# Rescheduling the hand-over from attention to the second FFN, with small reorderings of vector work in the opening FFN tile and at each batch boundary

A Trainium2 kernel in raw Bass, reviewed for correctness before it was run.

## The reference

~~~python
import numpy as np
import jax
import jax.numpy as jnp
def _softmax(x, axis=-1):
    return jax.nn.softmax(x, axis=axis)
def _gelu(x):
    return jax.nn.gelu(x, approximate=True)
def _silu(x):
    return jax.nn.silu(x)
def _sigmoid(x):
    return jax.nn.sigmoid(x)
def _layernorm(x, axis=-1, eps=1e-05):
    m = jnp.mean(x, axis=axis, keepdims=True)
    v = jnp.var(x, axis=axis, keepdims=True)
    return (x - m) / jnp.sqrt(v + eps)
def _scatter_add(tgt, idx, src, axis=0):
    return tgt.at[idx].add(src)
def _segment_sum(src, seg, n):
    return jax.ops.segment_sum(src, seg, n)
kernel_name = 'mk_macaron_d1_jaxref_r8_12f43a'
def setup_inputs(seed: int=0):
    np.random.seed(seed)
    _w = jnp.asarray
    def _L0_attn_setup():
        import jax, jax.numpy as jnp
        import numpy as np
        def _rope_cos_sin(m, d, dtype=jnp.float32):
            i = jnp.arange(d // 2, dtype=dtype)
            theta = jnp.power(jnp.asarray(10000.0, dtype), -2.0 * (i - 1.0) / d)
            pos = jnp.arange(m, dtype=dtype)
            ang = pos[:, None] * theta[None, :]
            return (jnp.cos(ang), jnp.sin(ang))
        def _rotate(t, cos, sin):
            te = t[..., 0::2]
            to = t[..., 1::2]
            re = te * cos + to * sin
            ro = -te * sin + to * cos
            return jnp.stack((re, ro), axis=-1).reshape(t.shape)
        key = jax.random.key(seed)
        k1, k2, k3, k4 = jax.random.split(key, 4)
        b, m, d = (4, 256, 128)
        scale = 1.0 / np.sqrt(d)
        return {'x': jax.random.normal(k1, (b, m, d), dtype=jnp.float32), 'w_q': jax.random.normal(k2, (d, d), dtype=jnp.float32) * scale, 'w_k': jax.random.normal(k3, (d, d), dtype=jnp.float32) * scale, 'w_v': jax.random.normal(k4, (d, d), dtype=jnp.float32) * scale}
    _L0_attn_in = _L0_attn_setup()
    def _L0_ffn_setup():
        import jax, jax.numpy as jnp
        import numpy as np
        from jax import lax
        DIM = 128
        INTER = 64
        N_EXPERTS = 16
        TOPK = 4
        ROUTE_SCALE = 2.5
        VOCAB = 4000
        def _silu_and_mul(gu):
            gate, up = jnp.split(gu, 2, axis=-1)
            return jax.nn.silu(gate) * up
        key = jax.random.key(seed)
        ks = jax.random.split(key, 8)
        x = jax.random.normal(ks[0], (2, 64, DIM), dtype=jnp.float32)
        input_ids = jax.random.randint(ks[1], (2, 64), 0, VOCAB)
        s = 0.02
        gate_w = jax.random.normal(ks[2], (N_EXPERTS, DIM), dtype=jnp.float32) * s
        gate_b = jax.random.normal(ks[3], (N_EXPERTS,), dtype=jnp.float32) * s
        w13 = jax.random.normal(ks[4], (N_EXPERTS, 2 * INTER, DIM), dtype=jnp.float32) * s
        w2 = jax.random.normal(ks[5], (N_EXPERTS, DIM, INTER), dtype=jnp.float32) * s
        w13_s = jax.random.normal(ks[6], (2 * INTER, DIM), dtype=jnp.float32) * s
        w2_s = jax.random.normal(ks[7], (DIM, INTER), dtype=jnp.float32) * s
        return {'x': x, 'input_ids': input_ids, 'gate_w': gate_w, 'gate_b': gate_b, 'w13': w13, 'w2': w2, 'w13_s': w13_s, 'w2_s': w2_s}
    _L0_ffn_in = _L0_ffn_setup()
    _d = {'L0_attn_x': _L0_attn_in['x'], 'L0_attn_w_q': _L0_attn_in['w_q'], 'L0_attn_w_k': _L0_attn_in['w_k'], 'L0_attn_w_v': _L0_attn_in['w_v'], 'L0_ffn_input_ids': _L0_ffn_in['input_ids'], 'L0_ffn_gate_w': _L0_ffn_in['gate_w'], 'L0_ffn_gate_b': _L0_ffn_in['gate_b'], 'L0_ffn_w13': _L0_ffn_in['w13'], 'L0_ffn_w2': _L0_ffn_in['w2'], 'L0_ffn_w13_s': _L0_ffn_in['w13_s'], 'L0_ffn_w2_s': _L0_ffn_in['w2_s']}
    _x0 = _d['L0_attn_x']
    _d['L0_attn_x'] = jax.random.normal(jax.random.fold_in(jax.random.key(seed), 1), (8, 1024, 128), dtype=_x0.dtype)
    del _x0
    return _d
def reference(L0_attn_x, L0_attn_w_q, L0_attn_w_k, L0_attn_w_v, L0_ffn_input_ids, L0_ffn_gate_w, L0_ffn_gate_b, L0_ffn_w13, L0_ffn_w2, L0_ffn_w13_s, L0_ffn_w2_s):
    def _L0_attn_ref(x, w_q, w_k, w_v):
        import jax, jax.numpy as jnp
        import numpy as np
        def _rope_cos_sin(m, d, dtype=jnp.float32):
            i = jnp.arange(d // 2, dtype=dtype)
            theta = jnp.power(jnp.asarray(10000.0, dtype), -2.0 * (i - 1.0) / d)
            pos = jnp.arange(m, dtype=dtype)
            ang = pos[:, None] * theta[None, :]
            return (jnp.cos(ang), jnp.sin(ang))
        def _rotate(t, cos, sin):
            te = t[..., 0::2]
            to = t[..., 1::2]
            re = te * cos + to * sin
            ro = -te * sin + to * cos
            return jnp.stack((re, ro), axis=-1).reshape(t.shape)
        b, m, d = x.shape
        q = jnp.einsum('bmd,ed->bme', x, w_q)
        k = jnp.einsum('bmd,ed->bme', x, w_k)
        v = jnp.einsum('bmd,ed->bme', x, w_v)
        cos, sin = _rope_cos_sin(m, d, x.dtype)
        q_rot = _rotate(q, cos, sin)
        k_rot = _rotate(k, cos, sin)
        scores = jnp.einsum('bqd,bkd->bqk', q_rot, k_rot) / jnp.sqrt(jnp.asarray(d, x.dtype))
        causal = jnp.tril(jnp.ones((m, m), dtype=bool))
        scores = jnp.where(causal[None], scores, jnp.asarray(-jnp.inf, scores.dtype))
        attn = jax.nn.softmax(scores, axis=-1)
        return jnp.einsum('bqk,bkd->bqd', attn, v)
    def _L0_ffn_ref(x, input_ids, gate_w, gate_b, w13, w2, w13_s, w2_s):
        import jax, jax.numpy as jnp
        import numpy as np
        from jax import lax
        DIM = 128
        INTER = 64
        N_EXPERTS = 16
        TOPK = 4
        ROUTE_SCALE = 2.5
        VOCAB = 4000
        def _silu_and_mul(gu):
            gate, up = jnp.split(gu, 2, axis=-1)
            return jax.nn.silu(gate) * up
        B, S, D = x.shape
        xt = x.reshape(-1, D)
        T = xt.shape[0]
        scores = jax.nn.sigmoid(xt.astype(jnp.float32) @ gate_w.T)
        biased = scores + gate_b
        _, idx = lax.top_k(biased, TOPK)
        w = jnp.take_along_axis(scores, idx, axis=-1)
        w = w / jnp.sum(w, axis=-1, keepdims=True)
        w = w * ROUTE_SCALE
        comb = jnp.zeros((T, N_EXPERTS), jnp.float32)
        comb = comb.at[jnp.arange(T)[:, None], idx].add(w)
        comb = comb.astype(x.dtype)
        def expert_body(y, args):
            w13_e, w2_e, c_e = args
            h = _silu_and_mul(xt @ w13_e.T)
            return (y + c_e[:, None] * (h @ w2_e.T), None)
        y, _ = lax.scan(expert_body, jnp.zeros_like(xt), (w13, w2, comb.T))
        y = y + _silu_and_mul(xt @ w13_s.T) @ w2_s.T
        return y.astype(x.dtype).reshape(B, S, D)
    x = L0_attn_x
    x = x + 0.5 * _L0_ffn_ref(_layernorm(x, axis=-1), L0_ffn_input_ids, L0_ffn_gate_w, L0_ffn_gate_b, L0_ffn_w13, L0_ffn_w2, L0_ffn_w13_s, L0_ffn_w2_s)
    x = x + _L0_attn_ref(_layernorm(x, axis=-1), L0_attn_w_q, L0_attn_w_k, L0_attn_w_v)
    x = x + 0.5 * _L0_ffn_ref(_layernorm(x, axis=-1), L0_ffn_input_ids, L0_ffn_gate_w, L0_ffn_gate_b, L0_ffn_w13, L0_ffn_w2, L0_ffn_w13_s, L0_ffn_w2_s)
    return x
_drawn_inputs = setup_inputs
def setup_inputs(seed=0):
    import zlib
    import numpy as np
    out = dict(_drawn_inputs(seed))
    spreads = {}
    factors = {'L0_ffn_gate_w': 8.0,
     'L0_ffn_gate_b': 8.0,
     'L0_ffn_w13': 8.0,
     'L0_ffn_w2': 8.0,
     'L0_ffn_w13_s': 8.0,
     'L0_ffn_w2_s': 8.0}
    for name, (base, spread) in spreads.items():
        noise = np.random.default_rng([zlib.crc32(name.encode()), seed]).standard_normal(out[name].shape)
        drawn = base * np.exp(spread * noise) if base else spread * noise
        out[name] = jnp.asarray(drawn.astype(out[name].dtype))
    for name, factor in factors.items():
        out[name] = (out[name] * factor).astype(out[name].dtype)
    return out
~~~

## The kernel before

This version passed the check below.

Parts that the change does not touch are left out, as marked.

~~~python
from contextlib import ExitStack
import numpy as np
import concourse.bass as bass
from concourse import mybir
P = 128
B, M, D = 8, 1024, 128
INTER, NEXP, TOPK = 64, 16, 4
ROUTE_SCALE = 2.5
EPS = 1e-5
TILE = 512
NB = TILE // P
TILES = B * M // TILE
PAIRS = NEXP * INTER // P
UNITS = PAIRS + 1
QB = M // P
SCORE_SCALE = float(1.0 / np.sqrt(np.float32(D)))
MASKED = -3.0e38
SENTINEL, TAKEN = -3.0e38, 3.0e38
TINY = 1.0e-30
ROUTE = 13
PT_CHUNKS = 12
RING = 4
TURNS = TILES // RING
F32 = mybir.dt.float32
F32R = mybir.dt.float32r
ALU = mybir.AluOpType
ACT = mybir.ActivationFunctionType
AX_X = mybir.AxisListType.X
G_BANK, U_BANK, YT_BANK, Y_BANK, T_BANK = (0, 1), (2, 3), 4, (5, 6), 7
PT_BANK, O_BANK, M_BANK = 4, 6, (5, 7)
SPREAD_BANK = 4, 5, 4, 4
START_U_BANK = 2, 3, 6
STEP_ITEMS = [[("xnT", 0), ("xnT", 1)], [("qk", 0), ("qk", 1)], [("v", 0), ("v", 1)], [("qk", 2), ("v", 2)],
              [("qk", 3), ("probT", 4)], [("probT", 5)], [("probT", 6), ("v", 3)], [("probT", 7)]]
SLOTS = [item for step in STEP_ITEMS for item in step]
HI_STEP = {3: 0, 4: 1, 6: 2, 7: 3}
TURNED = 2
XS_BANK = 5, 3
PACK_BANK = 1
LAST_BANK = 5, 7
FIRST_ITEMS = [[("qk", 0), ("xnT", 1)], [], [("qk", 1)], [], [], [("v", 0)], [("qk", 2)], [], []]
FIRST_BANK = {("xnT", 0): 7, ("qk", 0): 4, ("xnT", 1): 7, ("qk", 1): 7, ("v", 0): 7, ("qk", 2): 5, ("v", 1): 7,
              ("qk", 3): 5, ("v", 2): 7, ("v", 3): 3}
FIRST_SIN, FIRST_ADD = {2: 0, 4: 1}, {3: 0, 5: 1}
FIRST_HI = {5: 0, 7: 1}
FIRST_XN = [[], [], [0, 1], [2], [3, 4], [5], [6], [7], []]
XNT_STEP = 6
# ... lines 48 to 53 left out
QK = 4
ROPE_BUFS = 2
LAG = 3
ROPE_TILES = range(4, 10)
COMB_PAIRS = (0, 1), (1, 2), (2, 4), (4, 6), (6, PAIRS)
SPREAD = 4
SWAP_GROUP = 3
EVEN_ROWS = 4,
ON_DVE = 2
AHEAD = 3
WARM = 16, 5, 12, 10
G = P // NB
TURN_DMAS = 16 * NB
ROW_DMAS = 16 * NB
TURN_AHEAD = 4
ROOT_D = float(np.sqrt(np.float32(D)))
MEAN_SCALE, DEV_SCALE = -1.0 / (D * ROOT_D), 1.0 / ROOT_D
def macaron(nc, x, x_t, w13T, w2T, wqkvT, gwT, gate_b, ident_d, mask_d, cos_d, sin_d, comb_d, x1_d, x1_rows,
            x2_d, stat_d, out_t):
    x_v = x.rearrange("b (n p) d -> p (b n) d", p=P)
    with ExitStack() as ctx:
        def sb(name, shape, dt=F32):
            return ctx.enter_context(nc.sbuf_tensor(name, shape, dt))
        def sem(name):
            return ctx.enter_context(nc.semaphore(name))
        bank = ctx.enter_context(nc.psum_tensor("bank", [P, 8, 512], F32))
        X = sb("X", [P, (B + 1) * QB, D])
# ... lines 81 to 490 left out
        def _(pool):
# ... lines 492 to 620 left out
            def attn_pack(b):
# ... lines 622 to 628 left out
                nc.gpsimd.tensor_tensor(pack[:, :, 1, :], by_half(var_eps[:]), by_half(neg_half[:]),
                                        ALU.pow).then_inc(a_rstd_done, 1)
            def attn_center(b, n):
                pool.wait_ge(a_xT_loaded, 16 * (b - TURNED + 1))
                pool.wait_ge(a_rows_loaded[n], 16 * (b - TURNED + 1))
# ... lines 634 to 638 left out
                else:
                    xt = by_block(xt)
                    mean, xc = [t.rearrange("p (n a r) -> p n a r", a=NB, n=NB) for t in (mean, xc)]
                nc.gpsimd.tensor_tensor(xc, xt, mean, ALU.add).then_inc(a_xc_done, 1)
            def rope_sin(b, n):
                s, w, t = n % ROPE_BUFS, qk_part(n), qk_cols(n)
                pool.wait_ge(qk_swapped[s], 32 * (QK // ROPE_BUFS * b + n // ROPE_BUFS + 1))
                wait(pool, rot_done, QK * b + n - ROPE_BUFS + 1)
                nc.gpsimd.tensor_tensor(rope_s[s][:], qk_x[s], sin[:, w, t], ALU.mult).then_inc(rope_s_done, 1)
            def rope_add(b, n):
                s = n % ROPE_BUFS
                pool.wait_ge(rope_c_done, QK * b + n + 1)
                pool.wait_ge(rope_s_done, QK * b + n + 1)
                wait(pool, qkT_l_done, QK * b + n - ROPE_BUFS + 1)
                nc.gpsimd.tensor_tensor(rot[s][:], rope_c[s][:], rope_s[s][:], ALU.add).then_inc(rot_done, 1)
            def rope_low(b, p, n):
                pool.wait_ge(qkT_h_done, QK * b + n + 1)
                low_half(qkT_l[p][:, qk_part(n), qk_cols(n)], rot[n % ROPE_BUFS][:], qkT_h[p][:, qk_part(n), qk_cols(n)],
                         qkT_l_done)
            def attn_prep(b, p, center=True, ahead=True):
                rope_sin(b, 0)
                rope_add(b, 0)
                rope_sin(b, 1)
                rope_add(b, 1)
                rope_low(b, p, 0)
                rope_low(b, p, 1)
                if center:
                    attn_center(b + 1, 0)
                rope_sin(b, 2)
                rope_add(b, 2)
                rope_sin(b, 3)
                rope_add(b, 3)
                if center:
                    attn_center(b + 1, 1)
                if ahead:
                    attn_pack(b + 2)
                rope_low(b, p, 2)
                rope_low(b, p, 3)
            ffn(0)
            for n in range(2, QK):
                rope_sin(0, n)
                rope_add(0, n)
            attn_pack(TURNED)
            for n in range(2, QK):
                rope_low(0, 0, n)
            with pool.Fori(0, B // 2 - 2) as k:
                attn_prep(2 * k + 1, 1)
                attn_prep(2 * k + 2, 0)
            attn_prep(B - 3, 1)
            attn_prep(B - 2, 0)
            attn_prep(B - 1, 1, False, False)
            attn_center(B, 0)
            attn_center(B, 1)
            ffn(TILES)
        @block.scalar
        def _(act):
            def copy(dst, src):
                return nc.scalar.activation(dst, src, ACT.Copy)
            def ffn_xn(T, Tx, n):
                if n == 0:
                    act.wait_ge(neg_shift_done, opening_count(T) - 1)
                    act.wait_ge(xnT_ready, opening_count(T) - 1)
                at = NB * (T % 2) + n
                ins = nc.scalar.activation(xn[:, n, :], X[:, NB * Tx + n, :], ACT.Identity, bias=neg_shift[:, at:at + 1],
                                           scale=rstd[:, at:at + 1])
                if n == NB - 1:
                    ins.then_inc(xn_done, 1)
            def opening_xh(T, q):
                act.wait_ge(xnT_ready, opening_count(T))
                copy(xh[q][:], bank[:, T_BANK, :]).then_inc(xh_done, 1)
            def ffn_xh(T, q, base):
                act.wait_ge(gate_ready, UNITS * (T - 1))
                act.wait_ge(xs_done, scaled_count(T, base))
                copy(xh[q][:], bank[:, T_BANK, :]).then_inc(xh_done, 1)
            def ffn_means(T, Tx, q, part, base):
                act.wait_ge(mv_done, ln_count(T - 1, base))
                for n in (2 * part, 2 * part + 1):
                    x = row_block(Tx, n) if base else raw_block(Tx, n)
                    ins = nc.scalar.activation(unused[:, n, :, :], x, ACT.Identity, scale=MEAN_SCALE, accum_out=mv[:, NB * q + n, 0:1])
                if part:
                    ins.then_inc(means_done, 1)
            def ffn_vars(T, Tx, q, part, base):
                act.wait_ge(means_done, means_count(T, base))
                for n in (2 * part, 2 * part + 1):
                    x = row_block(Tx, n) if base else raw_block(Tx, n)
                    ins = nc.scalar.activation(unused[:, n, :, :], x, ACT.Square, bias=mv[:, NB * q + n, 0:1], scale=DEV_SCALE,
                                               accum_out=mv[:, NB * q + n, 1:2])
                if part:
# ... lines 727 to 825 left out
            def ffn(base):
# ... lines 827 to 860 left out
                T = base + TILES - 1
# ... lines 862 to 883 left out
            def attn_xh(b, n):
                act.wait_ge(a_xs_done, 2 * (b - TURNED) + n + 1)
                if isinstance(b, int) and b == B:
                    copy(xh[n][:], bank[:, LAST_BANK[n], :]).then_inc(xh_done, 1)
                else:
                    copy(xh_half[n][:], bank[:, XS_BANK[n], :]).then_inc(a_xh_done, 1)
            def attn_packT(b):
                act.wait_ge(a_pack_ready, b + 1)
                wait(act, a_stat_written, 16 * b)
                copy(packT[:], bank[0:4 * NB, PACK_BANK, 0:P]).then_inc(a_packT_done, 1)
            def attn_hi(n, b, p):
                act.wait_ge(rot_done, QK * b + n + 1)
                copy(qkT_h[p][:, qk_part(n), qk_cols(n)], rot[n % ROPE_BUFS][:]).then_inc(qkT_h_done, 1)
            def attn_exp(b, p, i):
                s, w = i % 2, (i + 1) * P
                act.wait_ge(negmax_done, QB * b + i + 1)
                if i >= 2:
                    act.wait_ge(probT_ready, PT_CHUNKS * b + chunk_index(i - 2, 1) + 1)
                else:
                    wait(act, probT_ready, PT_CHUNKS * (b - 1) + chunk_index(QB - 2 + i, 1) + 1)
                out = prob[s][:, 0:w]
                if i in EVEN_ROWS:
                    out = out.rearrange("p (a c) -> p a c", a=2)
                nc.scalar.activation(out, score_row(s, i), ACT.Exp, bias=negmax[s][:], scale=-1.0,
                                     accum_out=rowsum[p][:, i:i + 1]).then_inc(exp_done, 1)
            def attn_probT(b, i, c, last):
                s, m = i % 2, chunk_index(i, c)
                blocks = min(4, i + 1 - 4 * c)
                act.wait_ge(probT_ready, PT_CHUNKS * b + m + 1)
                if isinstance(b, int) and b == 0 and i == NB and c:
                    act.wait_ge(turn_written, turned_count(TILES - 2))
                if c == 0 and i >= 2:
                    act.wait_ge(pv_ready, QB * b + i - 1)
                elif c == 0:
                    wait(act, pv_ready, QB * (b - 1) + QB - 1 + i)
                copy(probT[s][:, 4 * c:4 * c + blocks, :].rearrange("p a c -> p (a c)"),
                     bank[:, probT_bank(i, c, last), 0:blocks * P]).then_inc(probT_done, 1)
            def ffn_prep(i):
                T = TILES
                if i == 2:
                    attn_xh(B, 0)
                elif i == 4:
                    ffn_exp_neg(T)
                elif i == 7:
                    attn_xh(B, 1)
                    nc.scalar.activation(table[:, 1:2], X[:, B * QB, 0:1], ACT.Silu)
            def attn_batch(b, p, first=False, last=False, ahead=True):
                for i in range(QB):
                    before, after = ([], []) if last else step_items(i)
                    if i == 0 and not first:
                        before, after = [], []
                    if i >= 1:
                        attn_probT(b, i, 0, last)
                    for item in before:
                        attn_item(item, b + 1, 1 - p)
                    if i == 0:
                        if not first and not last:
                            attn_xh(b + 1, 0)
                        attn_probT(b, i, 0, last)
                    if i == 2 and not first and not last:
                        attn_xh(b + 1, 1)
                    if i >= NB:
                        attn_probT(b, i, 1, last)
                    if i + 1 < QB:
                        attn_exp(b, p, i + 1)
                    elif not last:
                        attn_exp(b + 1, 1 - p, 0)
                    for item in after:
                        attn_item(item, b + 1, 1 - p)
                    if first and i in (0, 1):
                        attn_hi(i + 2, 0, 0)
                    if ahead and i == 1:
                        attn_packT(b)
                    if i in HI_STEP and not last:
                        attn_hi(HI_STEP[i], b + 1, 1 - p)
                    if last:
                        ffn_prep(i)
            ffn(0)
# ... lines 962 to 970 left out
        def _(dve):
# ... lines 972 to 981 left out
            def ln_apply(blocks, first_block, done, at=0):
# ... lines 983 to 985 left out
                ins.then_inc(done, 1)
            def ffn_xl(T, q, m=T_BANK):
                dve.wait_ge(xh_done, T + 1)
                nc.vector.tensor_tensor(xl[q][:], bank[:, m, :], xh[q][:].bitcast(F32),
                                        ALU.subtract).then_inc(xl_done, 1)
            def ffn_scale(T, base):
                dve.wait_ge(xc_done, scaled_count(T, base))
                dve.wait_ge(combT_done, T)
                nc.vector.tensor_tensor(bank[:, T_BANK, :], xc, rows[:, 1, :], ALU.mult).then_inc(xs_done, 1)
            def ffn_logits_turn(T, base):
                if base and T == base:
                    dve.wait_ge(logitsT_ready, T + 1)
# ... lines 998 to 1000 left out
                else:
                    dve.wait_ge(logitsT_copied, logitsT_count(T, base))
                    nc.vector.transpose(logits[:], logitsT[:]).then_inc(logits_ready, 1)
            def ffn_logit0(T):
                dve.wait_ge(logits_ready, T + 1)
                nc.vector.reduce_sum(logit0, logits[:].rearrange("p (n a e) -> p n e a", n=NB, a=2),
# ... lines 1007 to 1010 left out
            def ffn_logit(T):
                dve.wait_ge(route_step, ROUTE * T + 2)
                nc.vector.scalar_tensor_tensor(logit[:], away0[:], -2 * TINY, logit0, ALU.add, ALU.add).then_inc(route_step, 1)
            def ffn_denominator(T):
                dve.wait_ge(gsilu_done, T + 1)
                nc.vector.tensor_scalar_add(logit[:], gsilu, 1.0).then_inc(route_step, 3)
            def ffn_sigmoid(T):
                dve.wait_ge(route_step, ROUTE * T + 4)
                nc.vector.reciprocal(score, logit[:]).then_inc(route_step, 1)
# ... lines 1020 to 1022 left out
            def ffn_score(T):
                dve.wait_ge(gsilu_done, T + 1)
                dve.wait_ge(route_step, ROUTE * T + 4)
                nc.vector.tensor_tensor(score, gsilu, rlogit[:], ALU.mult).then_inc(route_step, 1)
            def ffn_bias(T):
                dve.wait_ge(route_step, ROUTE * T + 5)
                nc.vector.tensor_tensor(biased[:, :, 0:NEXP], score,
                                        gb[:].rearrange("p (a e) -> p a e", a=1).to_broadcast([P, NB, NEXP]),
                                        ALU.add).then_inc(route_step, 1)
            def ffn_biased(T):
                dve.wait_ge(route_step, ROUTE * T + 6)
            def ffn_max(T):
                for n in range(NB):
                    ins = nc.vector.max(top8[:, n, :], biased[:, n, 0:NEXP])
                ins.then_inc(route_step, 1)
            def ffn_take(T):
                dve.wait_ge(route_step, ROUTE * T + 7)
                nc.vector.tensor_copy(take[:, :, 0:TOPK], top8[:, :, 0:TOPK]).then_inc(route_step, 1)
            def ffn_taken(T):
                dve.wait_ge(route_step, ROUTE * T + 8)
            def ffn_mark(T):
                for n in range(NB):
                    ins = nc.vector.match_replace(marked[:, n, :], take[:, n, :], biased[:, n, :], TAKEN)
# ... lines 1046 to 1056 left out
            def ffn_comb(T):
                dve.wait_ge(route_step, ROUTE * T + 12)
                wait(dve, combT_done, T)
                nc.vector.scalar_tensor_tensor(comb[:, :, 0:NEXP], wsel, ROUTE_SCALE,
                                               rsum[:].rearrange("p (n e) -> p n e", e=1).to_broadcast([P, NB, NEXP]),
                                               ALU.mult, ALU.mult).then_inc(route_step, 1)
            def ffn_combT(T, q, ahead, base):
                dve.wait_ge(route_step, ROUTE * (T + 1))
                if ahead:
# ... lines 1066 to 1092 left out
            def end_hs():
                for a in range(2):
                    dve.wait_ge(end_silu, a + 1)
                    G = end_G(a)
# ... lines 1097 to 1144 left out
            def ffn_tile(base, turn, c, first_batch=None):
# ... lines 1146 to 1153 left out
                if start:
                    for j in range(2):
                        ffn_weighted(T, q, j)
                        ffn_h(T, q, j)
                    ffn_xl(N, 1 - q)
                    dve.wait_ge(x_loaded[3], 16)
                    ffn_stats(L, Lx, 1 - q)
                    ffn_weighted(T, q, 2)
                    ffn_stats_wait(L)
                    dve.wait_ge(var_done, 1)
                    dve.wait_ge(neg_mean_done, 1)
                    ffn_mv(L, 1 - q)
                    ffn_h(T, q, 2)
                    ffn_logits_turn(N, base)
                    ffn_logit0(N)
                    ffn_away0(N)
                    ffn_logit(N)
                    ffn_weighted(T, q, 3)
                    ffn_recip(N)
                    ffn_h(T, q, 3)
                    ffn_score(N)
                    ffn_bias(N)
                    ffn_biased(N)
                    ffn_max(N)
                    ffn_take(N)
                    ffn_taken(N)
                    ffn_weighted(T, q, 4)
                    ffn_mark(N)
                    ffn_h(T, q, 4)
                    ffn_weights(N)
                    for j in range(5, PAIRS):
                        ffn_weighted(T, q, j)
                        if j == 5:
                            ffn_combT(N, 1 - q, True, base)
                        ffn_h(T, q, j)
                    ffn_scale(T + 2, base)
                    ffn_h(T, q, PAIRS)
                    ffn_xl(T + 2, q)
                    return
                if last:
                    for j in range(PAIRS):
                        ffn_weighted(T, q, j)
                        ffn_h(T, q, j)
                        if j == 4:
                            residual(T - 1, back)
                        if j == 5 and not base:
                            ffn_turn(T - 1, back)
                        if first_batch == 1:
                            attn_start(j)
                    if base:
                        end_hs()
                        ffn_h_lo(T, q, PAIRS - 1, h_lo_end)
                        end_los()
                        return
                    ffn_h(T, q, PAIRS)
                    ffn_h_lo(T, q, PAIRS - 1, h_lo_done)
                    ffn_h_lo(T, q, PAIRS, h_lo_done)
                    return
                late = 1 if first else 0
                for j in range(PAIRS):
                    step = j - late
                    ffn_weighted(T, q, j)
                    if j == 0 and first_batch == 0:
                        attn_ln(0, 2)
                    if step == 1:
                        ffn_logit0(N)
                    elif step == 2:
                        ffn_recip(N)
                    elif step == 3:
                        ffn_take(N)
                        ffn_taken(N)
                        ffn_mark(N)
                    elif step == 4:
                        ffn_rsum(N)
# ... lines 1228 to 1231 left out
                    if step == 0:
                        ffn_logits_turn(N, base)
                    elif step == 1:
                        ffn_away0(N)
                        ffn_logit(N)
                    elif step == 2:
                        ffn_score(N)
                        ffn_bias(N)
                        ffn_biased(N)
                        ffn_max(N)
                    elif step == 3:
                        ffn_wsel(N)
                        ffn_wsum(N)
                    elif step == 4:
                        ffn_combT(N, 1 - q, t + 3 < TILES, base)
                    if j == NB + 1 and not first:
                        residual(T - 1, back)
# ... lines 1249 to 1258 left out
                if t + 2 < TILES:
                    ffn_xl(T + 2, q)
                if base and t + TURN_AHEAD < TILES:
                    turn_x2(t + TURN_AHEAD, turned[q])
# ... lines 1263 to 1270 left out
            def ffn_start():
# ... lines 1272 to 1283 left out
                ffn_mv(1, 1)
                ffn_xl(0, 0)
                dve.wait_ge(x_loaded[2], 16)
                ffn_stats(2, 2, 0)
# ... lines 1288 to 1290 left out
                ffn_mv(2, 0)
                ffn_logits_turn(0, 0)
                ffn_logit0(0)
                ffn_away0(0)
                ffn_logit(0)
                ffn_recip(0)
                dve.wait_ge(consts_set, 8)
                ffn_score(0)
                ffn_bias(0)
                ffn_top4(0)
                ffn_wsel(0)
                ffn_wsum(0)
# ... lines 1303 to 1305 left out
                ffn_comb(0)
                ffn_combT(0, 0, True, 0)
            def comb_spread(j):
                dve.wait_ge(route_step, ROUTE - 1)
# ... lines 1310 to 1315 left out
                ins.then_inc(spread_set, 1)
            def ffn_top4(T):
                ffn_biased(T)
                ffn_max(T)
                ffn_take(T)
                ffn_taken(T)
                ffn_mark(T)
            def ffn_weights(T):
                ffn_wsel(T)
                ffn_wsum(T)
# ... lines 1326 to 1347 left out
            def attn_item(item, b, p, prologue=False):
# ... lines 1349 to 1360 left out
                elif kind == "v":
                    dve.wait_ge(v_ready, QK * b + n + 1)
                    nc.vector.reduce_sum(v[p][:, 2 * n:2 * n + 2, :],
                                         bank[:, m, :].rearrange("p (n a d) -> p n d a", n=2, a=2), AX_X).then_inc(v_done, 1)
            def attn_scale(b, n):
                dve.wait_ge(a_xc_done, 2 * (b - TURNED) + n + 1)
                m = XS_BANK[n]
                xs, xc, root = bank[:, m, :], a_xc[n], a_rows[n][:, 1, :]
                if isinstance(b, int) and b == B:
                    if n == 0:
                        dve.wait_ge(probT_done, PT_CHUNKS * (B - 1))
                    xs, root = bank[:, LAST_BANK[n], :], by_group(root)
                    xs, xc = [t.rearrange("p (a n r) -> p a n r", a=NB, n=NB) for t in (xs, xc)]
                elif n == 0:
                    dve.wait_ge(v_done, QK * b)
                nc.vector.tensor_tensor(xs, xc, root, ALU.mult).then_inc(a_xs_done, 1)
            def attn_xl(b, n):
                dve.wait_ge(a_xh_done, 2 * b + n + 1)
                nc.vector.tensor_tensor(xl_half[n][:], bank[:, XS_BANK[n], :], xh_half[n][:].bitcast(F32),
                                        ALU.subtract).then_inc(a_xl_done, 1)
            def attn_max(b, i):
                s, w = i % 2, (i + 1) * P
                row = score_row(s, i)
                above = mask[:, M - i * P:M + P]
                if i in EVEN_ROWS:
                    above = above.rearrange("p (a c) -> p a c", a=2)
                nc.vector.tensor_tensor_reduce(row, row, above, -1.0, 0.0 - MASKED, ALU.add, ALU.min,
                                               negmax[s][:]).then_inc(negmax_done, 1)
            def attn_rrow(b, p, i):
                dve.wait_ge(exp_done, QB * b + i + 1)
                nc.vector.reciprocal(rrow[p][:, i:i + 1], rowsum[p][:, i:i + 1]).then_inc(rrow_done, 1)
            def attn_residual(b, p, i):
                dve.wait_ge(rrow_done, QB * b + i + 1)
                dve.wait_ge(pv_ready, QB * b + i + 1)
                xb = row_block(2 * b + i // NB, i % NB)
                nc.vector.scalar_tensor_tensor(xb, features(bank[:, O_BANK, 0:D]), rrow[p][:, i:i + 1], xb,
                                               ALU.mult, ALU.add).then_inc(attn_done, 1)
            def attn_stats(b):
                dve.wait_ge(a_stats_done, 2 * b + 2)
            def attn_ln(b, part):
                t = 0 if isinstance(b, int) and b == B else 2 * b
                if part < 2:
                    ln_stats(t + part, a_stats_done, NB * part)
                else:
                    ln_mean_var(QB, a_mv_done)
            def ffn_prep(i):
                T = TILES
                if i == 2:
                    attn_scale(B, 0)
                elif i == 3:
                    ffn_xl(T, 0, LAST_BANK[0])
                    ffn_stats(T + 2, 2, 0)
                    ffn_stats_wait(T + 2, T)
                    dve.wait_ge(a_rstd_done, B + 1)
                    ffn_mv(T + 2, 0)
                elif i == 4:
                    ffn_logits_turn(T, T)
                    ffn_logit0(T)
                elif i == 5:
                    ffn_denominator(T)
                    ffn_sigmoid(T)
                    ffn_bias(T)
                    ffn_top4(T)
                elif i == 6:
                    ffn_weights(T)
                    ffn_combT(T, 0, True, T)
            def attn_start(j):
                for item in FIRST_ITEMS[j - 1] if j else []:
                    attn_item(item, 0, 0, True)
                if j == 2:
                    dve.wait_ge(x_done, ROW_DMAS * 6)
                if j in (2, 4):
                    attn_ln(2, j // 2 - 1)
                if j == 4:
                    attn_stats(2)
                    dve.wait_ge(a_neg_shift_done, 2)
                    attn_ln(2, 2)
            def attn_batch(b, p, first, last, ahead):
                for i in range(QB):
                    if i + 1 < QB or not last:
                        dve.wait_ge(scores_ready, QB * b + i + 2)
                    if i == QB - 1 and ahead:
                        attn_stats(b + 3)
                        dve.wait_ge(a_rstd_done, b + 3)
                    if i >= 1:
                        attn_rrow(b, p, i - 1)
                    elif not first:
                        attn_rrow(b - 1, 1 - p, QB - 1)
                    if i + 1 < QB:
                        attn_max(b, i + 1)
                    elif not last:
                        attn_max(b + 1, 0)
                    if last and i == 0:
                        ffn_prep(i)
                    if first and i == 0:
                        attn_item(("v", 2), 0, 0, True)
                    if first and i == 0:
                        attn_item(("xnT", 0), b + 1, 1 - p)
                        attn_item(("v", 3), 0, 0, True)
                    if i >= 1:
                        attn_residual(b, p, i - 1)
                    elif not first:
                        attn_residual(b - 1, 1 - p, QB - 1)
                    if not first and not last and i == 0:
                        attn_scale(b + 1, 0)
                    if last and i >= 1:
                        ffn_prep(i)
                    elif not last:
                        if i == 0 and not first:
                            attn_xl(b + 1, 0)
                        if i == 1 and not first:
                            attn_scale(b + 1, 1)
                        if i == 2 and not first:
                            attn_xl(b + 1, 1)
                        for item in sum(step_items(i), []):
                            if item != ("xnT", 0) and (first or item[0] != "xnT"):
                                attn_item(item, b + 1, 1 - p)
                    if first and i == 1:
                        ffn_turn(TILES - 1, RING - 1)
                    if i == QB - 3 and ahead:
                        dve.wait_ge(x_done, ROW_DMAS * (TILES - 4 if first else TILES))
                    if i >= QB - 3 and ahead:
                        attn_ln(b + 3, i - (QB - 3))
                    if isinstance(b, int) and B - 3 <= b < B - 1 and i in (4, 6):
                        a = i // 2 - 2
                        turn_x2(2 * (b - B + 3) + a, a_turned[a])
            ffn(0)
            attn_batch(0, 0, True, False, True)
            with dve.Fori(0, B // 2 - 2) as k:
                attn_batch(2 * k + 1, 1, False, False, True)
                attn_batch(2 * k + 2, 0, False, False, True)
            attn_batch(B - 3, 1, False, False, True)
            attn_batch(B - 2, 0, False, False, False)
            attn_batch(B - 1, 1, False, True, False)
            attn_rrow(B - 1, 1, QB - 1)
            dve.wait_ge(combT_done, TILES + 1)
            attn_scale(B, 1)
            ffn_stats(TILES + 3, 3, 1)
            ffn_xl(TILES + 1, 1)
            ffn_stats_wait(TILES + 3, TILES)
            ffn_mv(TILES + 3, 1)
# ... lines 1502 to 1504 left out
        def _(pe):
# ... lines 1506 to 1642 left out
            def ffn(base):
# ... lines 1644 to 1655 left out
                T = base + TILES - 1
# ... lines 1657 to 1771 left out
                    k0, k1 = wide * c, min(wide * (c + 1), (i + 1) * P)
                    dst = bank[:, 2 * s + c, 0:k1 - k0]
                    ins = mm3(dst, qkT_h[p][:, 0, qs], qkT_l[p][:, 0, qs], qkT_h[p][:, 1, k0:k1], qkT_l[p][:, 1, k0:k1])
                ins.then_inc(scores_ready, 1)
            def attn_probT(b, i, c, last):
                s, m = i % 2, chunk_index(i, c)
                if c == 0:
                    pe.wait_ge(exp_done, QB * b + i + 1)
                if c == 0:
                    wait(pe, probT_done, PT_CHUNKS * (b if i else b - 1) + chunk_index((i - 1) % QB, 0) + 1)
                elif last:
                    if i > NB:
                        pe.wait_ge(probT_done, PT_CHUNKS * b + chunk_index(i - 1, 1) + 1)
                else:
                    kind2, n2 = SLOTS[SLOTS.index(("probT", i)) - 2]
                    if kind2 == "qk":
                        pe.wait_ge(rope_c_done, QK * (b + 1) + n2 + 1)
                    elif kind2 == "v":
                        pe.wait_ge(v_done, QK * (b + 1) + n2 + 1)
                    else:
                        pe.wait_ge(probT_done, PT_CHUNKS * b + chunk_index(n2, 1) + 1)
                blocks = min(4, i + 1 - 4 * c)
                for a in range(blocks):
                    k0 = (4 * c + a) * P
                    ins = nc.tensor.transpose(bank[:, probT_bank(i, c, last), a * P:(a + 1) * P], prob[s][:, k0:k0 + P], ident[:])
                ins.then_inc(probT_ready, 1)
            def attn_pv(b, p, i):
                s = i % 2
                wait(pe, attn_done, QB * b + i)
                for kb in range(i + 1):
                    if kb % 4 == 0:
                        pe.wait_ge(probT_done, PT_CHUNKS * b + chunk_index(i, kb // 4) + 1)
                    ins = mm(bank[:, O_BANK, 0:D], probT[s][:, kb, :], v[p][:, kb, :], kb == 0, kb == i)
                ins.then_inc(pv_ready, 1)
            def ffn_prep(i):
                T = TILES
                if i == 4:
                    pe.wait_ge(probT_done, PT_CHUNKS * (B - 1))
                    pe.wait_ge(v_done, QK * B)
                    pe.wait_ge(rope_c_done, QK * B)
                    ffn_logitsT(T, 0)
            def attn_packT(b):
                pe.wait_ge(a_rstd_done, b + TURNED + 1)
                nc.tensor.transpose(bank[0:4 * NB, PACK_BANK, 0:P], pack[:].rearrange("p h k n -> p (h k n)"),
                                    ident[:]).then_inc(a_pack_ready, 1)
            def attn_batch(b, p, first=False, last=False, ahead=True):
                for i in range(QB):
                    if i + 1 < QB and not (first and i == 0):
                        if first and i == NB:
                            pe.wait_ge(v_done, QK)
                        if i == 3 and ahead:
                            pe.wait_ge(a_packT_done, b + 1)
                        if i == 4 and not first and not last:
                            pe.wait_ge(a_xl_done, 2 * (b + 1) + 2)
                        attn_scores(b, p, i + 1)
                    elif not last and i + 1 == QB:
                        attn_scores(b + 1, 1 - p, 0)
                    before, after = ([], []) if last else step_items(i)
                    if i == 0:
                        before, after = [], before + after
                        if not first:
                            after = []
                    if i == 2 and ahead:
                        attn_packT(b)
                    if first and i >= 1:
                        pe.wait_ge(v_done, (i - 1) // 2 + 1)
                    if i >= 1:
                        attn_pv(b, p, i - 1)
                    elif not first:
                        attn_pv(b - 1, 1 - p, QB - 1)
                    if last:
                        ffn_prep(i)
                    attn_probT(b, i, 0, last)
# ... lines 1845 to 1884 left out
def kernel(**inputs):
# ... lines 1886 to 1900 left out
    arrays = {
        "x": a["L0_attn_x"], "x_t": x_t, "w13T": w13T, "w2T": w2T, "wqkvT": wqkvT, "gwT": a["L0_ffn_gate_w"].T,
        "gate_b": np.tile(a["L0_ffn_gate_b"].reshape(1, NEXP), (P, 1)),
# ... lines 1904 to 1907 left out
    args = [nc.dram_tensor(k, v.shape, mybir.dt.from_np(v.dtype), kind="ExternalInput").ap() for k, v in arrays.items()]
    args.append(nc.dram_tensor("comb_rows", (2, G, TILE), F32, kind="Internal").ap())
    args.append(nc.dram_tensor("x1_t", (D, B * M), F32, kind="Internal").ap())
    args.append(nc.dram_tensor("x1_rows", (TILES, P, TILE), F32, kind="Internal").ap())
    args.append(nc.dram_tensor("x2_t", (D, B * M), F32, kind="Internal").ap())
    args.append(nc.dram_tensor("stat_rows", (4, TILE), F32, kind="Internal").ap())
    args.append(nc.dram_tensor("out_x_t", (D, B * M), F32, kind="ExternalOutput").ap())
# ... lines 1915 to 1919 left out
~~~

## The change

The change starts the second FFN's first tile earlier, under the last attention batch. The centering, scaling, high/low split, logits and routing of tile `TILES` each move about one row step forward. The layer-norm statistics of tile `TILES + 2` move back to step 6 to make room. At each batch boundary the vector engine now scales the next batch before the previous batch's last residual, and in the opening tile it forms `xl` before the shared expert's `h`, so that waiting engines are released sooner.

~~~diff
--- before.py
+++ after.py
@@ -671,8 +671,10 @@
                 if center:
                     attn_center(b + 1, 1)
                 if ahead:
                     attn_pack(b + 2)
+                if not center:
+                    attn_center(b + 1, 0)
                 rope_low(b, p, 2)
                 rope_low(b, p, 3)
             ffn(0)
             for n in range(2, QK):
@@ -686,9 +688,8 @@
                 attn_prep(2 * k + 2, 0)
             attn_prep(B - 3, 1)
             attn_prep(B - 2, 0)
             attn_prep(B - 1, 1, False, False)
-            attn_center(B, 0)
             attn_center(B, 1)
             ffn(TILES)
         @block.scalar
         def _(act):
@@ -919,11 +920,11 @@
                 copy(probT[s][:, 4 * c:4 * c + blocks, :].rearrange("p a c -> p (a c)"),
                      bank[:, probT_bank(i, c, last), 0:blocks * P]).then_inc(probT_done, 1)
             def ffn_prep(i):
                 T = TILES
-                if i == 2:
+                if i == 1:
                     attn_xh(B, 0)
-                elif i == 4:
+                elif i == 3:
                     ffn_exp_neg(T)
                 elif i == 7:
                     attn_xh(B, 1)
                     nc.scalar.activation(table[:, 1:2], X[:, B * QB, 0:1], ACT.Silu)
@@ -1186,10 +1187,10 @@
                         if j == 5:
                             ffn_combT(N, 1 - q, True, base)
                         ffn_h(T, q, j)
                     ffn_scale(T + 2, base)
+                    ffn_xl(T + 2, q)
                     ffn_h(T, q, PAIRS)
-                    ffn_xl(T + 2, q)
                     return
                 if last:
                     for j in range(PAIRS):
                         ffn_weighted(T, q, j)
@@ -1404,27 +1405,32 @@
                 else:
                     ln_mean_var(QB, a_mv_done)
             def ffn_prep(i):
                 T = TILES
-                if i == 2:
+                if i == 1:
                     attn_scale(B, 0)
+                elif i == 2:
+                    ffn_xl(T, 0, LAST_BANK[0])
                 elif i == 3:
-                    ffn_xl(T, 0, LAST_BANK[0])
+                    ffn_logits_turn(T, T)
+                    ffn_logit0(T)
+                elif i == 4:
+                    ffn_denominator(T)
+                    ffn_sigmoid(T)
+                    ffn_bias(T)
+                    ffn_biased(T)
+                    ffn_max(T)
+                elif i == 5:
+                    ffn_take(T)
+                    ffn_taken(T)
+                    ffn_mark(T)
+                    ffn_weights(T)
+                    ffn_combT(T, 0, True, T)
+                elif i == 6:
                     ffn_stats(T + 2, 2, 0)
                     ffn_stats_wait(T + 2, T)
                     dve.wait_ge(a_rstd_done, B + 1)
                     ffn_mv(T + 2, 0)
-                elif i == 4:
-                    ffn_logits_turn(T, T)
-                    ffn_logit0(T)
-                elif i == 5:
-                    ffn_denominator(T)
-                    ffn_sigmoid(T)
-                    ffn_bias(T)
-                    ffn_top4(T)
-                elif i == 6:
-                    ffn_weights(T)
-                    ffn_combT(T, 0, True, T)
             def attn_start(j):
                 for item in FIRST_ITEMS[j - 1] if j else []:
                     attn_item(item, 0, 0, True)
                 if j == 2:
@@ -1456,14 +1462,14 @@
                         attn_item(("v", 2), 0, 0, True)
                     if first and i == 0:
                         attn_item(("xnT", 0), b + 1, 1 - p)
                         attn_item(("v", 3), 0, 0, True)
+                    elif not last and i == 0:
+                        attn_scale(b + 1, 0)
                     if i >= 1:
                         attn_residual(b, p, i - 1)
                     elif not first:
                         attn_residual(b - 1, 1 - p, QB - 1)
-                    if not first and not last and i == 0:
-                        attn_scale(b + 1, 0)
                     if last and i >= 1:
                         ffn_prep(i)
                     elif not last:
                         if i == 0 and not first:
@@ -1804,9 +1810,9 @@
                     ins = mm(bank[:, O_BANK, 0:D], probT[s][:, kb, :], v[p][:, kb, :], kb == 0, kb == i)
                 ins.then_inc(pv_ready, 1)
             def ffn_prep(i):
                 T = TILES
-                if i == 4:
+                if i == 3:
                     pe.wait_ge(probT_done, PT_CHUNKS * (B - 1))
                     pe.wait_ge(v_done, QK * B)
                     pe.wait_ge(rope_c_done, QK * B)
                     ffn_logitsT(T, 0)
~~~

## The check

The check is the build for the chip, then a run in the instruction-level simulator with its race detector on. The run must end, and the outputs must be finite and agree with the reference within bounds. The ways it can end:

A. it passes
B. a data race: two accesses to the same memory (SBUF, PSUM or DRAM) that nothing orders, a PSUM bank conflict among them
C. a semaphore race: a wait that different increments can meet, or an increment or clear that is not ordered with a wait and can change what the wait sees
D. deadlock or hang: instructions wait on each other for ever, whether the build finds the cycle, the simulator stops, or the run times out
E. NaN or inf turns up in an output or on the way
F. wrong values: finite, but they differ from the reference by more than the check allows
G. a read of memory that was never written or still holds another tile's data, or an access out of bounds
H. the build refuses the kernel: no space, an operand or instruction that the hardware rules do not allow, or a check of the builder such as low-precision accumulation
I. the chip stops the program with an error

## The review, before the run

Several helper bodies are not shown, so some points below are inferred from call patterns.

**Batch boundary, bank 5.** `attn_scale(b + 1, 0)` now runs before `attn_residual(b - 1, 1 - p, QB - 1)` and loses that residual's `pv_ready` wait.
- `SLOTS` reuses a bank at distance two. `("v", 3)` has index 12 (bank 5) and `("probT", 7)` has index 13 (bank 7).
- The last user of bank 5 is therefore v3, covered by `dve.wait_ge(v_done, QK * b)`. The earlier probT5 read is ordered through the PE's wait before v3.
- `xh_half` is rewritten only after `a_xs_done`. DVE has by then waited for every `v_ready` of the batch. Safe.
- The `elif not last and i == 0` branch is reached only when not `first`, as before.

**Pool.** `attn_center(B, 0)` moves ahead of two `rope_low` calls.
- `a_xc_done` still counts 13, then 14.
- Its row load follows `attn_packT(B - 2)` at PE step 2 of batch B-2. Tiles 0 and 1 are turned in batch B-3. Neither visible producer needs `rope_low(B - 1, 1, 2)`. It costs latency at most.

**Last batch, banks 5 and 7.**
- `attn_scale(B, 0)` at i=1 waits for `probT_done` 84, and act's copy follows `a_xs_done` 13.
- `ffn_xl` at i=2 waits for `xh_done`. PE forms the logits at i=3, presumably after `xl_done`.
- The second probT chunk first appears at i=4, after the logits in PE order. Whether or not it reuses bank 5, the `xl` read comes first.
- The waits on `v_done` 32 and `rope_c_done` 32 moved with the logits.
- `ffn_exp_neg` at act step 3 matches `ffn_logit0` at DVE step 3 and `ffn_denominator` at step 4.

**Opening tile.** `ffn_xl(T + 2, q)` now precedes `ffn_h(T, q, PAIRS)`.
- The old act write of `xh[q]` had only `gate_ready` to protect it from PE reads of unit 8. That count must already cover those reads, and `xl` inherits the order through `xh_done`.
- A cycle would need act to wait for `h` of unit 8 before `ffn_xh`; nothing shown does.

**Routing counts.** Biased, max, take, mark, weights and combT keep their order, so the `route_step` values are unchanged.

**Least trusted: `ffn_combT(T, 0, True, T)` at i=5, ahead of `ffn_stats(T + 2, 2, 0)` and `ffn_mv(T + 2, 0)` at i=6.** Before, the statistics ran at i=3 and combT at i=6.

The third argument is `ahead`. The body waits for `ROUTE * (T + 1)` and then has an `if ahead:` branch that is not shown. The regular call passes `t + 3 < TILES`. With N = T+1, that asks whether tile N+2 exists. Every old call has tile N+2's statistics first:
- `ffn_mv(2, 0)` before `ffn_combT(0, 0, True, 0)`;
- `ffn_mv(L, 1 - q)`, with L apparently 3, before `ffn_combT(N, 1 - q, True, base)` with N=1;
- `ffn_mv(TILES + 2)` before combT of `TILES`;
- `ffn_mv(TILES + 3, 1)` before the regular call for `TILES + 1`.

The data layout agrees. The printed `ffn_comb` fills `comb` only in `0:NEXP`, but `comb_rows` has G = 32 rows per buffer. `stat_rows` has just the attention's four rows. The FFN's broadcast `rows`, holding mean and rstd, most plausibly come from the spare comb columns. combT of tile N would then carry the statistics of N+2, and `if ahead:` would wait for their rstd, with `base` needed for the count.

If so, DVE at i=5 waits for the rstd of tile `TILES + 2`. That rstd waits for `mv_done`, which only DVE's own `ffn_mv` at i=6 raises. DVE executes in order, so neither step can proceed. Act and PE then stall on `negmax` and on later scores. A missing wait would instead send stale statistics and give wrong values.

Numerics, shapes and dtypes are unchanged.

Chances: A 0.20, B 0.06, C 0.01, D 0.66, E 0.01, F 0.04, G 0.01, H 0.01, I 0.00.

Forecast: D

## The result

The version deadlocked.

~~~text
DeadlockException: Deadlock detected!
simulate(): machine quiescent with 8 timeline(s) still parked — deadlock:
  core 0 I-12092: parked on SemWait { wait: SyncWait { sync_type: semaphore, id: 223, ant_name: Some("attn_done"), wait_mode: sem_ge_imm, wait_value: Some(62), wait_reg: None }, receive_overhead_ns: 12 }
  core 0 I-1865: parked on SemWait { wait: SyncWait { sync_type: semaphore, id: 136, ant_name: Some("mv_done"), wait_mode: sem_ge_imm, wait_value: Some(17), wait_reg: None }, receive_overhead_ns: 35 }
  core 0 I-1867: parked on DeviceAcquire { device: Engine { engine: Pool, component: WAIT_STAGE }, role: OTHER, parts: DeviceParts { mask: 65535, mode: 0 } }
  core 0 I-1869: parked on DeviceAcquire { device: Engine { engine: Pool, component: WAIT_STAGE }, role: OTHER, parts: DeviceParts { mask: 65535, mode: 0 } }
  core 0 I-1871: parked on DeviceAcquire { device: Engine { engine: Pool, component: WAIT_STAGE }, role: OTHER, parts: DeviceParts { mask: 65535, mode: 0 } }
  core 0 I-3983: parked on SemWait { wait: SyncWait { sync_type: semaphore, id: 217, ant_name: Some("negmax_done"), wait_mode: sem_ge_imm, wait_value: Some(64), wait_reg: None }, receive_overhead_ns: 4 }
  core 0 I-715: parked on SemWait { wait: SyncWait { sync_type: semaphore, id: 157, ant_name: Some("combT_done"), wait_mode: sem_ge_imm, wait_value: Some(17), wait_reg: None }, receive_overhead_ns: 0 }
  core 0 I-7815: parked on SemWait { wait: SyncWait { sync_type: semaphore, id: 138, ant_name: Some("rstd_done"), wait_mode: sem_ge_imm, wait_value: Some(16), wait_reg: None }, receive_overhead_ns: 11 }
  Core 0: DVE waits for PL, PL waits for ACT, ACT waits for DVE.
  The program has branches, so an instruction said to be still to come may never run.
  Core 0: DVE is stuck at I-7815 (EventSemaphore, just before kernel.py:1070): rstd_done (Sem138) is 15 and must be >= 16. PL I-1869 (TensorTensor, kernel.py:530) would add 1, but comes 2 instructions after I-1865, where PL is stuck; 5 more instructions would add to it.
  Core 0: PL is stuck at I-1865 (TensorTensor, kernel.py:506): mv_done (Sem136) is 16 and must be >= 17. ACT I-4045 (Activation, kernel.py:725) would add 1, but comes 40 instructions after I-3983, where ACT is stuck; 13 more instructions would add to it.
  Core 0: ACT is stuck at I-3983 (EventSemaphore, just before kernel.py:908): negmax_done (Sem217) is 63 and must be >= 64. DVE I-14022 (ISA, kernel.py:1388) would add 1, but comes 5 instructions after I-7815, where DVE is stuck.
[cut]
~~~

## The repair

A later version passed the same check. Against the failing version:

~~~diff
--- before.py
+++ after.py
@@ -1400,42 +1400,42 @@
                 dve.wait_ge(a_stats_done, 2 * b + 2)
             def attn_ln(b, part):
                 t = 0 if isinstance(b, int) and b == B else 2 * b
                 if part < 2:
                     ln_stats(t + part, a_stats_done, NB * part)
                 else:
                     ln_mean_var(QB, a_mv_done)
             def ffn_prep(i):
                 T = TILES
-                if i == 1:
+                if i == 0:
+                    ffn_stats(T + 2, 2, 0)
+                    ffn_stats_wait(T + 2, T)
+                    dve.wait_ge(a_rstd_done, B + 1)
+                    ffn_mv(T + 2, 0)
+                elif i == 1:
                     attn_scale(B, 0)
                 elif i == 2:
                     ffn_xl(T, 0, LAST_BANK[0])
                 elif i == 3:
                     ffn_logits_turn(T, T)
                     ffn_logit0(T)
                 elif i == 4:
                     ffn_denominator(T)
                     ffn_sigmoid(T)
                     ffn_bias(T)
                     ffn_biased(T)
                     ffn_max(T)
                 elif i == 5:
                     ffn_take(T)
                     ffn_taken(T)
                     ffn_mark(T)
                     ffn_weights(T)
                     ffn_combT(T, 0, True, T)
-                elif i == 6:
-                    ffn_stats(T + 2, 2, 0)
-                    ffn_stats_wait(T + 2, T)
-                    dve.wait_ge(a_rstd_done, B + 1)
-                    ffn_mv(T + 2, 0)
             def attn_start(j):
                 for item in FIRST_ITEMS[j - 1] if j else []:
                     attn_item(item, 0, 0, True)
                 if j == 2:
                     dve.wait_ge(x_done, ROW_DMAS * 6)
                 if j in (2, 4):
                     attn_ln(2, j // 2 - 1)
                 if j == 4:
                     attn_stats(2)
~~~

## Which parts matter

Each of these was run through the same check:

- only the part of the repair at lines 1409 to 1409 (from `if i == 1:`) of the failing version: failed with a data race ("RaceCondition: Single-core race (core 0) / READ(stats) without proper synchronization with prior op WRITE(stats) which is DVE instruction #1238, but this READ is only synchronized with DVE instructions through #1234. / Prior Instruction I-7834 : DVE BNStats out=[dt.float32@stats_set:[[48, 128], [1, 6]]] in=[dt.float32@X_set+1024:[[9216, 128], [128, 4], [1, 32]]] ")
- only the part of the repair at lines 1428 to 1432 (from `elif i == 6:`) of the failing version: deadlocked, as before

## Why

**Fault.** The change moved `ffn_combT(T, 0, True, T)` in DVE's `ffn_prep` to `i == 5`. It moved `ffn_stats(T + 2, 2, 0)`, `ffn_stats_wait(T + 2, T)`, `dve.wait_ge(a_rstd_done, B + 1)` and `ffn_mv(T + 2, 0)` from `i == 3` to `i == 6`. With `ahead=True`, combT waits for `rstd_done`, which depends on that later block.

**Place of the wait.** DVE is stuck just before `kernel.py:1070`. `if ahead:` is line 1065 of the version before and, one line having been added above it, 1066 after. Line 1070 is the fourth line below it. Step 5 calls nothing else that is defined there.

**Order of events in the last batch, b = 7.**
1. DVE step 5 runs `attn_max(7, 6)`, which brings `negmax_done` to 8·7 + 7 = 63, then `attn_residual` of row 4, which brings `attn_done` to 61. It then enters combT and waits for `rstd_done` 16, which stands at 15.
2. Pool I-1869 would add that one, but Pool is two instructions earlier, at I-1865, waiting for `mv_done` 17 with 16 present.
3. On DVE, `ffn_mv(T + 2, 0)` comes in step 6, after the combT at which DVE stands. DVE runs in order and never gets there.
4. The tool names another source of `mv_done`, ACT I-4045 at `kernel.py:725`, the `ACT.Square` call of `ffn_vars`. It comes 40 instructions after ACT's own stop: `attn_exp(7, 1, 7)` needs `negmax_done` 64, which `attn_max(7, 7)` gives in DVE step 6.

So DVE waits for Pool, and the `mv_done` increments of the DVE block and of ACT both lie behind DVE's stop. The parked `attn_done` 62 matches `attn_pv(7, 1, 6)` on PE, which needs the residual of row 5, also in DVE step 6. The parked `combT_done` 17 follows from the unfinished combT of tile 16.

**Repair.** It puts the four-line block at `i == 0`, ahead of combT in DVE order, and deletes it at `i == 6`. The call `if last and i == 0: ffn_prep(i)` was already there. Pool's 17th `mv_done` can then arrive before DVE reaches the `rstd_done` wait. ACT's order is untouched, so the release comes from the DVE block. This is a cure: no wait is removed or weakened.

**Parts.**
- Adding the block at `i == 0` alone gave a data race on `stats`. That copy and everything before it on DVE also stand in the passing version, so the race must come from the second copy at `i == 6`. The likely reason is that its `ffn_stats_wait` value is already met by the first copy's increments. The race also indicates that DVE got past combT in step 5.
- Deleting the block at `i == 6` alone deadlocked as before. Nothing then produces the statistics in time.

Both parts are needed: one removes the deadlock, the other the duplicate.

**Kept by the repair.** The passing version keeps the moved `attn_center(B, 0)`, the earlier steps in ACT and PE `ffn_prep`, the swapped `ffn_xl` in the opening tile, the moved `attn_scale(b + 1, 0)`, and combT at step 5.

**Not settled.** The bodies of `ffn_mv`, of combT's `ahead` branch and of Pool's part are not printed. What combT takes from the rstd of the later tile, and why `rstd_done` runs one below `mv_done`, stay open. The instructions that the tool counts as still to raise `mv_done`, 1 + 13 = 14, would fit one per tile for tiles 18 to 31 if each runs once; for `rstd_done` it counts 1 + 5 = 6. That is a reading of the count, not something the tool states.

## On a chip

Yes, the kernel would hang on a chip too, since no remaining instruction can satisfy the waits. This rests on the code, on the Trainium skill's PSUM page, which makes the VectorE queue a strict FIFO, and on its page on debugging hangs, which names unsatisfiable semaphore waits as a usual cause of kernel hangs. A chip run is not shown.

## The review in hindsight

The forecast and the cause were right. The deciding step was to read the third argument `ahead` together with `t + 3 < TILES`, to see that each old call of `ffn_combT` it listed had the statistics of the tile two further on before it, and to notice that the new order broke this. That gave the `rstd_done` to `mv_done` to DVE chain without the hidden branch.

One detail was incomplete and one was wrong. The review says of `mv_done` that "only DVE's own `ffn_mv` at i=6 raises" it. That may hold for the 17th increment, since the printed `ffn_means` first waits on `mv_done` at `ln_count(T - 1, base)`, but the tool names an ACT increment as well, and the printed `ffn_means` and `ffn_vars` write the two columns of `mv` through `accum_out`. The step left out was to show that ACT's increment also lies behind DVE's stop, through `negmax_done` 64. The cycle closes either way.

It also had PE stall "on later scores". PE issues the scores of row 7 in step 6 and stops, by the wait value 62, at `wait(pe, attn_done, QB * b + i)` in `attn_pv`.

## What to carry to other kernels

When work is moved between steps of an in-order engine, list for each moved call the semaphores it waits on, follow them through the other engines, and check that no needed increment now comes later on the same engine. A flag such as `ahead` can carry a dependency on a different tile, so compare the order at every existing call before changing one. When a block that raises counted semaphores is copied instead of moved, recheck every wait value that counts its increments: here the copy without the deletion turned the deadlock into a data race.
